# A change to a kernel

A Trainium2 kernel in raw Bass. Each change is traced through the code before it is run; then its result is given, and at the end why.

## The inputs

From the reference program:

~~~python
kernel_name = 'mk_seq_preln_d1_jaxref_r4_b1bb38'
~~~

The reference program's inputs, by name, type and shape:

~~~text
L0_attn_q_x: float32 [4, 2048, 256]
L0_attn_ln1_w: float32 [256]
L0_attn_ln1_b: float32 [256]
L0_attn_wq: float32 [256, 256]
L0_attn_bq: float32 [256]
L0_attn_wk: float32 [256, 256]
L0_attn_bk: float32 [256]
L0_attn_wv: float32 [256, 256]
L0_attn_bv: float32 [256]
L0_attn_wo: float32 [256, 256]
L0_attn_bo: float32 [256]
L0_attn_ln2_w: float32 [256]
L0_attn_ln2_b: float32 [256]
L0_attn_fc_w: float32 [256, 1024]
L0_attn_fc_b: float32 [1024]
L0_attn_proj_w: float32 [1024, 256]
L0_attn_proj_b: float32 [256]
L0_ffn_gate_w: float32 [8, 256]
L0_ffn_gate_b: float32 [8]
L0_ffn_expert_w: float32 [8, 256, 256]
L0_ffn_expert_b: float32 [8, 256]
~~~

## The kernel

This version passes the check below. Parts that the changes do not touch are left out, as marked.

~~~python
import numpy as np
from contextlib import ExitStack
import concourse.bass as bass
from concourse import mybir
BATCH, SEQ, D = 4, 2048, 256
H, HD = 16, 16
MLP = 4 * D
E = 8
TOP = 2
P = 128
NC = D // P
NM = MLP // P
T = 512
SUB = T // P
TILES = BATCH * SEQ // T
PER_BATCH = SEQ // T
RING = 4
XRING = 4
X2RING = 1
SLOTS = 4
NQ = 4
QT = T // NQ
HALF = QT // 2
TB = 2
TA = 2 * TB
BLOCK = TA * H
KG = HALF // (2 * TA)
ROUNDS = 4
TERMS = ((0, 0), (1, 0), (0, 1))
EPS = 1e-5
DEN_EPS = 1e-6
LAG = {"L": 0, "DS": 0, "D1": 0, "X": 0, "DV": 0, "DQ": 0, "DK": 0, "K0": 1, "K1": 1, "VL": 1, "VT": 1, "B0": 1, "Y": 2, "N": 2, "A2": 2, "R": 2, "YB": 2, "SA": 2, "N0": 2,
       "H": 2, "J7": 3, "JA": 3, "XS": 4, "J2": 4, "Z": 4, "E": 4, "F1": 7, "F3": 7, "F4": 7, "FX": 7, "XL": 7, "F2": 7}
FULL = ["L", "XS", "VL", "K0", "M1", "J2", "Y", "M2", "K1", "DS", "M3", "Z", "D1", "N0", "M4", "XL", "X", "J7", "JA", "YB", "E", "VT", "N", "DV", "A2",
        "DQ", "R", "DK", "F1", "H", "F3", "F4", "SA", "B0", "FX", "F2"]
HEAD = ["L", "XS", "VL", "K0", "M1", "J2", "Y", "M2", "K1", "DS", "M3", "Z", "D1", "N0", "M4", "XL", "E", "X", "J7", "JA", "YB", "G", "VT", "N", "DV", "A2",
        "DQ", "R", "DK", "F1", "H", "F3", "F4", "SA", "B0", "FX", "F2"]
def of_round(r):
    return "BC" if r[0] == "M" else r[0], int(r[1]) - 1
def rounds(name):
    out = {}
    for r in range(ROUNDS):
        c, b = {
            "pw_full0": (1, 0), "pw_free0": (1, 0), "pw_full1": (1, 0), "pw_free1": (1, 0), "rest_ready": (2, 0),
            "sa_full0": (0, r % 2 == 0), "sa_free0": (0, r % 2 == 0), "sa_full1": (0, r % 2 == 0), "sa_free1": (0, r % 2 == 0),
            "sc_full": (0, r == 1), "sc_free": (0, r == 1),
            "nd_out": (0, 16 * (r % 2)), "num_in0": (0, 48 * (r == 1)), "num_in1": (0, 48 * (r == ROUNDS - 1)),
        }[name]
        out.update({f"B{r + 1}": int(b), f"C{r + 1}": int(c), f"M{r + 1}": int(b) + int(c)})
    return out
INC = {
    "sa_full0": {"X": 1, "DV": 1, "DK": 1, **rounds("sa_full0")}, "sa_free0": {"X": 1, "DV": 1, "DK": 1, **rounds("sa_free0")},
    "sa_full1": {"X": 1, "DV": 1, "DK": 1, **rounds("sa_full1")}, "sa_free1": {"X": 1, "DV": 1, "DK": 1, **rounds("sa_free1")},
    "sb_full0": {"E": 1, "A2": 1, "F1": 1}, "sb_free0": {"E": 1, "A2": 1, "F1": 1}, "sb_full1": {"E": 1, "A2": 1, "F1": 1}, "sb_free1": {"E": 1, "A2": 1, "F1": 1},
    "pw_full0": {"W1": 1, "WS": 1, "VT": 1, "DQ": 1, "H": 1, "G": 1, **rounds("pw_full0")},
    "pw_free0": {"W1": 1, "WS": 1, "VT": 1, "DQ": 1, "H": 1, "G": 1, **rounds("pw_free0")},
    "pw_full1": {"VT": 1, "DQ": 1, "H": 1, **rounds("pw_full1")},
    "pw_free1": {"VT": 1, "DQ": 1, "H": 1, **rounds("pw_free1")},
    "sc_full": {"B0": 1, **rounds("sc_full")}, "sc_free": {"B0": 1, **rounds("sc_free")},
    "pj_full0": {"J7": 1, "F3": 1, "F2": 1}, "pj_free0": {"JA": 1, "F3": 1, "F2": 1},
    "pj_full1": {"J7": 1, "F3": 1, "F2": 1}, "pj_free1": {"JA": 1, "F3": 1, "F2": 1},
    "x_in": {"L": 16},
    "x2_out": {"XS": 16}, "x2_in": {"XL": 16},
    "var_ready": {"DS": 1, "A2": 1}, "rstd_ready": {"DS": 1, "A2": 1},
# ... lines 65 to 79 left out
    "x_sum": {"P": 1, "FX": 2 * E},
    "choice_ready": {"G": 1}, "chosen_in": {"P": 16, "G": 64},
    "pool_chain": {"YB": 1},
}
PARTS = {"DQ": (0, NC), "DK": (NC, 2 * NC), "DV": (2 * NC, 3 * NC)}
class Place:
    def __init__(self, stage, i, base, rates):
        self.stage, self.i, self.base, self.rates = stage, i, base, rates
        self.t = i - LAG[stage] if stage in LAG else None
    def at(self, name, more=0):
        value = self.base.get(name, 0) + more
        for index, rate in self.rates:
            if rate.get(name, 0):
                value = index * rate[name] + value
        return value
def total(stages):
    out = {}
    for name, by in INC.items():
        out[name] = sum(by.get(s, 0) for s in stages)
    return out
def plus(a, b, times=1):
    return {k: a.get(k, 0) + times * b.get(k, 0) for k in INC}
def walk(eng, run):
    base = total(["P"])
    def stages(names, i, rates):
        nonlocal base
        for s in names:
            run(Place(s, i, base, rates))
            base = plus(base, total([s]))
    def loop(lo, hi, names):
        nonlocal base
        rate = total(names)
        at = base
        with eng.Fori(0, hi - lo) as k:
            stages(names, k + lo, [(k, rate)])
        base = plus(at, rate, hi - lo)
    first = ["L", "DS", "D1", "X", "DV", "DQ", "DK"]
    second = ["K0", "K1", "VL", "VT", "B0"]
    late = ["XS", "J2", "Z", "E"]
    last = ["XL", "F1", "F3", "F4", "FX", "F2"]
    def without(names, *out):
        return [s for s in names if s not in out]
    stages(["DS"], 0, [])
    stages(["L"], 1, [])
    stages(["D1", "W1", "X", "DV", "DQ", "DK"], 0, [])
    stages(["DS", "D1", "VL", "K0", "K1", "X", "DV", "DQ", "DK", "WS", "VT", "B0"], 1, [])
    stages([s.replace("M", "B") for s in without(FULL, "J7", "JA", *late, *last)], 2, [])
    stages(without(FULL, *late, *last), 3, [])
    loop(4, 7, without(FULL, *last))
    at, rate, head = base, total(FULL), total(HEAD)
    epoch = plus(head, rate, PER_BATCH - 1)
    with eng.Fori(0, 2) as e:
        stages(HEAD, e * PER_BATCH + 7, [(e, epoch)])
        with eng.Fori(0, PER_BATCH - 1) as k:
            stages(FULL, e * PER_BATCH + k + 8, [(e, epoch), (k, rate)])
    base = plus(at, epoch, 2)
    stages(HEAD, 15, [])
    stages(without(FULL, *first), 16, [])
    stages(without(FULL, *first, *second), 17, [])
    stages(["XS", "C1", "J2", "C2", "Z", "C3", "C4", "XL", "J7", "JA", "E", "F1", "F3", "F4", "FX", "F2"], 18, [])
    stages(["XS", "J2", "Z", "XL", "E", "G", "F1", "F3", "F4", "FX", "F2"], 19, [])
    loop(20, 23, last)
def build(nc, x, wqkv, wo, fcw, pjw, gw, ew, eb, cols, rows, ident_d, mask_d, out):
    f32 = mybir.dt.float32
    f32r = mybir.dt.float32r
    ALU = mybir.AluOpType
    ACT = mybir.ActivationFunctionType
    AX = mybir.AxisListType.X
    ctx = ExitStack()
    with ctx:
        def sb(name, shape, dt=f32):
            return ctx.enter_context(nc.sbuf_tensor(name, shape, dt))
        def sem(name):
            return ctx.enter_context(nc.semaphore(name))
# ... lines 154 to 160 left out
        NCOL = 4 * NC + 3 * NC + NM
# ... lines 162 to 197 left out
        fqk = sb("fqk", [P, 2 * NC, T])
        kq = sb("kq", [P, 2, 2, H * HALF])
        kd, qd = kq[:, 0], kq[:, 1]
        vb = sb("vb", [P, 2 * NQ * KG, 2 * HD])
        vd = sb("vd", [P, H * HALF])
        am = sb("am", [P, NQ, 512])
        expb, relub = am[:, 0:2], am[:, 2:4]
        nd = sb("nd", [P, NC + 2, T])
        ot = sb("ot", [P, H, QT])
        w_x = nd[:, NC + 1].rearrange("p (c d) -> p c d", c=NC)
        num, den = nd[:, 0:NC], nd[:, NC]
        x1 = sb("x1", [P, SUB, D])
        pb128 = sb("pb128", [P, NC, P])
# ... lines 211 to 219 left out
        choice_i = ctx.enter_context(nc.sbuf_tensor("choice_i", [P, 4], mybir.dt.int32))
        ps = ctx.enter_context(nc.psum_tensor("ps", [P, NQ, 512], f32))
        sa, sb2 = [ps[:, n] for n in range(2)], [ps[:, 2 + n] for n in range(2)]
        pw = [ctx.enter_context(nc.psum_tensor(f"pw{n}", [P, 512], f32))[:, :] for n in range(2)]
        pj = [ctx.enter_context(nc.psum_tensor(f"pj{n}", [P, 512], f32)) for n in range(2)]
        qk_dram = [nc.dram_tensor(f"scratch_{n}", (2, 4 * NQ, D, HALF // 2), f32, kind="Internal").ap() for n in "qk"]
        x2_dram = nc.dram_tensor("scratch_x2", (TILES, P, SUB, D), f32, kind="Internal").ap()
        v_dram = nc.dram_tensor("scratch_v", (D, T), f32, kind="Internal").ap()
        nd_dram = nc.dram_tensor("scratch_nd", (NQ, 2 * HD, H, QT), f32, kind="Internal").ap()
        S = {name: sem(name) for name in INC}
# ... lines 230 to 232 left out
        x0_in = sem("x0_in")
        split_done = sem("split_done")
        x_t = x.rearrange("(n s p) d -> n p s d", s=SUB, p=P)
        out_t = out.rearrange("(n s p) d -> n p s d", s=SUB, p=P)
        block = ctx.enter_context(nc.Block())
        held = sem("held")
        def waiter(eng, own=False):
            def wait(name, value):
                if not isinstance(value, int) or value > 0:
                    eng.wait_ge(S[name], value)
                    if own and not isinstance(value, int):
                        eng.sem_inc(held, 1)
            return wait
        def qk_bank(j):
            return (pw[j], f"pw_full{j}") if j < NC else (sa[j % NC], f"sa_full{j % NC}")
        def more_chosen(eng):
            return eng.value_load(choice_i[0:1, TOP:TOP + 1], min_val=0, max_val=1)
        @block.sync
        def _(sp):
            wait = waiter(sp, own=True)
            sp.dma_start(x_sb[:, 0], x_t[0]).then_inc(x0_in, 16)
            for n, (dst, src) in enumerate([
                (ident[:, :], ident_d), (col[:, :], cols), (w_qkv[:, :, :, :], wqkv), (row[:, :], rows),
                (mask[:, :], mask_d), (w_fc32, fcw), (w_o32, wo), (w_pj32, pjw),
                (w_g[:, :, :], gw),
            ]):
                sp.dma_start(dst, src).then_inc(w_in[n], 16)
            def run(p):
                at = p.at
# ... lines 262 to 269 left out
                if p.stage == "XL":
                    wait("x2_out", at("x2_out"))
                    wait("out_stored", at("out_stored"))
                    sp.dma_start(out_sb[:, :, :], x2_dram[p.t]).then_inc(S["x2_in"], 16)
                if p.stage in ("DQ", "DK"):
                    for n, c in ((0, "q"),) if p.stage == "DQ" else ((1, "k"),):
                        for m in range(NC):
                            wait("f_ready", at("f_ready", m + 1))
                            sp.dma_start(qk_dram[n][p.t % 2].rearrange("u (c p) t -> c p u t", p=P)[m],
                                         fqk[:, NC * n + m].rearrange("p (u t) -> p u t", t=HALF // 2)
                                         ).then_inc(S[f"{c}_out"], 16)
                if p.stage == "VL":
                    wait("v_out", at("v_out"))
                    for u in range(2):
                        wait(f"pw_full{u}", at(f"pw_full{u}"))
                    if isinstance(p.t, int) and p.t == 0:
                        sp.wait_ge(const_done, 4)
                    src = v_dram.rearrange("(h d) (j b v t) -> j b v d h t", d=HD, j=NQ, b=2, v=2)
                    for j in range(NQ):
                        for b in range(2):
                            for v in range(2):
                                sp.dma_start(vd[2 * j + b::2 * NQ].rearrange("p (v h t) -> p v h t", v=2, h=H)[:, v],
# ... lines 292 to 312 left out
                if p.stage == "FX":
                    wait("choice_ready", at("choice_ready"))
                    more = more_chosen(sp)
                    with sp.If(more > 0):
                        with sp.Fori(0, E) as e:
                            sp.wait_ge(S["x_sum"], at("x_sum", 2 * e))
                            sp.sem_inc(held, 1)
                            sp.dma_start(w_x, ew[:, e]).then_inc(S["xw_in"], 16)
                            sp.dma_start(b_e[:, TOP], eb[:, e]).then_inc(S["xw_in"], 16)
                    with sp.Else():
                        sp.sem_inc(S["xw_in"], 32 * E)
                if p.stage == "F2":
                    for u in range(2):
                        wait(f"pj_free{u}", at(f"pj_free{u}", 1))
                    sp.dma_start(out_t[p.t], out_sb[:, :, :]).then_inc(S["out_stored"], 16)
            walk(sp, run)
            sp.wait_ge(S["out_stored"], 16 * (TILES + 1))
        @block.gpsimd
        def _(pool):
            wait = waiter(pool)
            nc.gpsimd.memset(mhalf[:, :], -0.5).then_inc(const_done, 1)
            nc.gpsimd.memset(vd[:, :], 0.0).then_inc(const_done, 1)
            nc.gpsimd.memset(vb[:, :, :], 1.0).then_inc(const_done, 1)
            nc.gpsimd.memset(held_act[:, :], 0.0).then_inc(const_done, 1)
            nc.gpsimd.memset(zero[:, :], 0.0).then_inc(const_done, 1)
            for j in range(NQ):
                nc.gpsimd.memset(den_eps[32 * j:32 * (j + 1)], DEN_EPS).then_inc(const_done, 1)
                pool.wait_ge(const_done, 6 + 2 * j)
                nc.gpsimd.memset(den_eps[32 * j:32 * j + HD], 0.0).then_inc(const_done, 1)
            pool.wait_ge(const_done, 5 + 2 * NQ)
            pool.wait_ge(w_in[3], 16)
            pool.sem_inc(S["s_ready"], 1)
            pool.sem_inc(S["acc_ready"], 1)
            pool.sem_inc(S["out_stored"], 16)
            for name in ("x_mm", "x_ge", "x_sum"):
                pool.sem_inc(S[name], 1)
            pool.sem_inc(S["xw_in"], 16)
            pool.sem_inc(S["chosen_in"], 16)
            def rows_of(lo):
                return row[:, lo:lo + D].unsqueeze(1).broadcast_to([P, SUB, D])
            def run(p):
                at = p.at
                if p.stage == "DS":
                    wait("var_ready", at("var_ready", 1))
                    nc.gpsimd.tensor_tensor(rs1[:, p.t % RING], var2[:, :, :],
                                            mhalf[:, :].rearrange("p (a s) -> p a s", a=2), ALU.pow).then_inc(S["rstd_ready"], 1)
                if p.stage == "YB":
                    wait("y_ready", at("y_ready"))
                    for u in range(2):
                        wait(f"pj_free{u}", at(f"pj_free{u}"))
                    nc.gpsimd.tensor_tensor(x1[:, :, :], x1[:, :, :], rows_of(0), ALU.add).then_inc(S["yb_ready"], 1)
                    slot = x_sb[:, p.t % XRING]
                    nc.gpsimd.tensor_tensor(slot, slot, rows_of(D), ALU.add).then_inc(S["pool_chain"], 1)
                if p.stage == "A2":
                    wait("var_ready", at("var_ready", 1))
                    nc.gpsimd.tensor_tensor(rs[:, :], var2[:, 0], mhalf[:, 0:SUB], ALU.pow).then_inc(S["rstd_ready"], 1)
                if p.stage == "SA":
                    slot = x_sb[:, p.t % XRING]
                    wait("h_ready", at("h_ready"))
                    wait("acc_ready", at("acc_ready"))
                    wait("pool_chain", at("pool_chain"))
                    pool.sem_inc(held, 1)
                    nc.gpsimd.tensor_tensor(slot, slot, x1[:, :, :], ALU.add).then_inc(S["s_ready"], 1)
                if p.stage == "J2":
                    wait("varz_ready", at("varz_ready", 1))
                    nc.gpsimd.tensor_tensor(rsz[:, :], varz[:, :], mhalf[:, 0:SUB], ALU.pow).then_inc(S["rstdz_ready"], 1)
            walk(pool, run)
        @block.scalar
        def _(act):
            wait = waiter(act)
            act.wait_ge(fold_done, 1)
            act.wait_ge(const_done, 5 + 2 * NQ)
            def run(p):
                at = p.at
                if p.stage == "X":
                    wait("rest_ready", at("rest_ready"))
                    wait("acc_ready", at("acc_ready"))
                    for c in range(NC):
                        wait(f"sa_full{c}", at(f"sa_full{c}", 1))
# ... lines 392 to 446 left out
                if p.stage == "G":
# ... lines 448 to 453 left out
                    for n in range(TOP):
                        e = act.value_load(choice_i[0:1, n:n + 1], min_val=0, max_val=E - 1)
                        act.dma_start(w_e[:, n], ew[:, e]).then_inc(S["chosen_in"], 16)
                        act.dma_start(b_e[:, n], eb[:, e]).then_inc(S["chosen_in"], 16)
                if p.stage in ("F1", "F3"):
                    if p.stage == "F3":
                        nc.scalar.activation(held_act[:, 1:2], held_act[:, 0:1], ACT.Gelu)
                    e = 0 if p.stage == "F1" else 1
                    if e == 0:
                        wait("v_out", at("v_out"))
                    wait("chosen_in", at("chosen_in"))
                    wait("acc_ready", at("acc_ready", -NC * e))
                    for m in range(NC):
                        name, bank = (("sb", sb2[m]), ("pj", pj[m][:, :]))[e]
                        wait(f"{name}_full{m}", at(f"{name}_full{m}", 1))
                        nc.scalar.activation((ge, ge3)[e][:, m], bank, ACT.Gelu,
                                             bias=b_e[:, e, m:m + 1]).then_inc(S[f"{name}_free{m}"], 1)
                if p.stage == "FX":
                    more = more_chosen(act)
                    with act.If(more > 0):
                        wait("acc_ready", at("acc_ready"))
                        wait("v_out", at("v_out"))
                        with act.Fori(0, E) as e:
                            for m in range(NC):
                                act.wait_ge(S["x_mm"], at("x_mm", 2 * e + m + 1))
                                nc.scalar.activation(ge[:, m], pj[m][:, :], ACT.Gelu,
                                                     bias=b_e[:, TOP, m:m + 1]).then_inc(S["x_ge"], 1)
                    with act.Else():
                        act.sem_inc(S["x_ge"], 2 * E)
            walk(act, run)
        @block.vector
        def _(dve):
            wait = waiter(dve)
            def run(p):
                at = p.at
                links = [0]
                def link(ins):
                    links[0] += 1
                    ins.then_inc(S["dve_chain"], 1)
                    wait("dve_chain", at("dve_chain", links[0]))
                def transposed(*banks):
                    for name in banks:
                        wait(name, at(name))
                def hold():
                    nc.vector.memset(held_at[:, :], 0.0)
                def stats(src, into):
                    hold()
                    for s in range(SUB):
                        last = nc.vector.bn_stats(stat[:, s], src[:, s])
                    link(last)
                    hold()
                    for s in range(SUB):
                        last = nc.vector.bn_aggr(into[:, s], stat[:, s])
                    link(last)
                def normed(dst, src, mean, rstd):
                    for s in range(SUB):
                        last = nc.vector.tensor_scalar(dst[:, s], src[:, s], mean(s), rstd(s), ALU.subtract, ALU.mult)
                    return last
                if p.stage in ("DS", "D1", "Y"):
                    slot = p.t % XRING
                    m1 = mv1[:, p.t % RING]
                    r1 = rs1[:, p.t % RING]
                if p.stage == "DS":
                    if isinstance(p.t, int) and p.t == 0:
                        dve.wait_ge(x0_in, 16)
                    wait("x_in", at("x_in"))
                    stats(x_sb[:, slot], mv)
                    nc.vector.tensor_copy(m1, mv[:, :, :])
                    nc.vector.tensor_scalar(var2[:, 0], mv[:, :, 1], 1.0 + EPS, EPS * EPS, ALU.mult, ALU.add)
                    nc.vector.tensor_scalar(var2[:, 1], mv[:, :, 1], EPS, None, ALU.add).then_inc(S["var_ready"], 1)
                if p.stage == "D1":
                    wait("rstd_ready", at("rstd_ready"))
                    transposed("sa_full0", "sa_full1")
                    normed(xhat, x_sb[:, slot], lambda s: m1[:, s, 0:1], lambda s: r1[:, 0, s:s + 1]).then_inc(S["xhat_ready"], 1)
                if p.stage == "W1":
                    dve.wait_ge(w_in[1], 16)
                    dve.wait_ge(const_done, 4)
                    wait("pw_full0", at("pw_full0", 1))
                    nc.vector.tensor_tensor(b_qkv, b_qkv, pw[0][:, 0:3 * NC], ALU.add).then_inc(S["pw_free0"], 1)
# ... lines 533 to 538 left out
                    nc.vector.tensor_tensor(b_fc, b_fc, pw[0][:, 0:NM], ALU.add).then_inc(S["pw_free0"], 1)
# ... lines 540 to 551 left out
                if p.stage in ("DQ", "DK"):
                    c = p.stage[1].lower()
                    wait(f"{c}_out", at(f"{c}_out"))
                    for j in range(*PARTS[p.stage]):
# ... lines 556 to 558 left out
                        nc.vector.scalar_tensor_tensor(fqk[:, j], expb[:, j % 2], 1.0, relub[:, j % 2],
                                                       ALU.min, ALU.add).then_inc(S["f_ready"], 1)
                def masked():
                    wait("sc_full", at("sc_full", 1))
                    for j in range(NQ):
                        last = nc.vector.tensor_tensor(am[:, j].rearrange("p (k n) -> p k n", n=BLOCK),
                                                       ps[:, j].rearrange("p (k n) -> p k n", n=BLOCK),
                                                       mask[:, 0:BLOCK].unsqueeze(1).broadcast_to([P, KG, BLOCK]), ALU.mult)
                    last.then_inc(S["sc_free"], 1)
                if p.stage == "B0":
                    wait("f_ready", at("f_ready"))
                    masked()
                elif p.stage[0] in "BCM":
                    parts, r = of_round(p.stage)
                    for u in range(2):
                        if "C" in parts:
                            m = 2 * r + u
                            wait(f"pw_free{u}", at(f"pw_free{u}", 1))
                            nc.vector.tensor_tensor(hidden[:, m % SLOTS, 1], gelub[:, u], hidden[:, m % SLOTS, 0].bitcast(f32),
                                                    ALU.subtract).then_inc(S["rest_ready"], 1)
# ... lines 579 to 585 left out
                def divided(half):
                    def part(tile):
                        return tile.rearrange("p c (j b t) -> p c j b t", j=NQ, b=2)[:, :, :, half]
                    d = part(nd[:, NC:NC + 1])[:, 0]
                    wait(f"num_in{half}", at(f"num_in{half}"))
                    link(nc.vector.reciprocal(d, d))
                    for c in range(NC):
                        n = part(num)[:, c]
                        last = nc.vector.tensor_tensor(n, n, d, ALU.mult)
                    link(last)
# ... lines 596 to 618 left out
                if p.stage == "JA":
# ... lines 620 to 623 left out
                    for u in range(2):
                        wait(f"pj_full{u}", at(f"pj_full{u}"))
                        nc.vector.tensor_tensor(x2[:, 2 * u:2 * u + 2], pj[u][:, :].rearrange("p (s d) -> p s d", d=D),
                                                x_sb[:, p.t % XRING, 2 * u:2 * u + 2], ALU.add).then_inc(S[f"pj_free{u}"], 1)
                if p.stage == "J2":
                    x2 = x2_sb[:, p.t % X2RING]
                    for u in range(2):
                        wait(f"pj_free{u}", at(f"pj_free{u}"))
                    stats(x2, mvz)
                    nc.vector.tensor_scalar(varz[:, :], mvz[:, :, 1], EPS, None, ALU.add).then_inc(S["varz_ready"], 1)
                if p.stage == "Z":
                    x2 = x2_sb[:, p.t % X2RING]
                    wait("rstdz_ready", at("rstdz_ready"))
                    transposed("pw_full0", "pw_full1")
                    normed(z, x2, lambda s: mvz[:, s, 0:1], lambda s: rsz[:, s:s + 1]).then_inc(S["z_ready"], 1)
                if p.stage == "G":
                    for c in range(NC):
                        wait(f"sb_free{c}", at(f"sb_free{c}"))
                    link(nc.vector.reduce_sum(gs[:, 0:NC], pooled[:, :, :], AX))
                    for c in range(NC):
                        last = nc.vector.tensor_copy(pb128[:, c], gs[:, c:c + 1].broadcast_to([P, P]))
                    last.then_inc(S["pool_ready"], 1)
                    wait("pw_full0", at("pw_full0", 1))
                    link(nc.vector.scalar_tensor_tensor(g8[:, LOGIT], pw[0][:, 0:E], 1.0 / SEQ, row[:, 2 * D:2 * D + E],
                                                        ALU.mult, ALU.add))
                    nc.vector.memset(held_at[:, :], 0.0).then_inc(S["pw_free0"], 1)
                    link(nc.vector.max(g8[:, TOP8], g8[:, LOGIT]))
                    nc.vector.tensor_scalar(g8[:, SHIFTED], g8[:, LOGIT], g8[:, TOP8, 0:1], None,
# ... lines 652 to 670 left out
                        last = nc.vector.scalar_tensor_tensor(g8[:, ONE + n], g8[:, RANK], g8[:, RANK8, n:n + 1],
                                                              g8[:, GATE], ALU.is_equal, ALU.mult)
                    link(last)
                    nc.vector.reduce_sum(gtop[:, :], g8[:, ONE:ONE + TOP], AX).then_inc(S["gate_ready"], 1)
                if p.stage == "F1":
                    wait("gate_ready", at("gate_ready"))
                    for m in range(NC):
                        wait(f"sb_free{m}", at(f"sb_free{m}", 1))
                        nc.vector.tensor_scalar(acc[:, m], ge[:, m], gtop[:, 0:1], None, ALU.mult).then_inc(S["acc_ready"], 1)
                if p.stage == "F4":
                    for m in range(NC):
                        wait(f"pj_free{m}", at(f"pj_free{m}"))
                        wait("acc_ready", at("acc_ready", m))
                        nc.vector.scalar_tensor_tensor(acc[:, m], ge3[:, m], gtop[:, 1:2], acc[:, m],
                                                       ALU.mult, ALU.add).then_inc(S["acc_ready"], 1)
                if p.stage == "FX":
                    more = more_chosen(dve)
                    with dve.If(more > 0):
                        with dve.Fori(0, E) as e:
                            for m in range(NC):
                                dve.wait_ge(S["x_ge"], at("x_ge", 2 * e + m + 1))
                                nc.vector.scalar_tensor_tensor(acc[:, m], ge[:, m], g8[:, REST, bass.ds(e, 1)], acc[:, m],
                                                               ALU.mult, ALU.add).then_inc(S["x_sum"], 1)
                    with dve.Else():
                        dve.sem_inc(S["x_sum"], 2 * E)
                if p.stage == "F2":
                    wait("x2_in", at("x2_in"))
                    for u in range(2):
                        wait(f"pj_full{u}", at(f"pj_full{u}", 1))
                        o = out_sb[:, 2 * u:2 * u + 2]
                        nc.vector.tensor_tensor(o, pj[u][:, :].rearrange("p (s d) -> p s d", d=D), o,
                                                ALU.add).then_inc(S[f"pj_free{u}"], 1)
            walk(dve, run)
        @block.tensor
        def _(pe):
            wait = waiter(pe)
            for n in range(3):
                pe.wait_ge(w_in[n], 16)
            features_copied = []
            def run(p):
                at = p.at
                def empty(name, *more):
                    for c in range(2):
                        wait(f"{name}_free{c}", at(f"{name}_free{c}", *more))
                def transposed(bank, src, c):
                    for s in range(SUB):
                        last = nc.tensor.transpose(bank[:, P * s:P * (s + 1)], src[:, s, P * c:P * (c + 1)], ident[:, :])
                    return last
                def transposes(name, banks, src):
                    for c in range(NC):
                        wait(f"{name}_free{c}", at(f"{name}_free{c}"))
                        transposed(banks[c], src, c).then_inc(S[f"{name}_full{c}"], 1)
                def expert(bank, w, m):
                    for c in range(NC):
                        last = nc.tensor.matmul(bank, w[:, c, P * m:P * (m + 1)], zT[:, p.t % RING, c],
                                                start=(c == 0), stop=(c == NC - 1))
                    return last
# ... lines 728 to 765 left out
                def scores(b):
                    wait("sc_free", at("sc_free"))
                    for k in range(KG):
                        for v in range(2):
                            for j in range(NQ):
                                rows = slice(32 * j, 32 * j + HD)
                                cols = slice(BLOCK * KG * v + k, BLOCK * KG * (v + 1), KG)
                                last = nc.tensor.matmul(ps[BLOCK * v:BLOCK * (v + 1), j, BLOCK * k:BLOCK * (k + 1)],
                                                        kd[rows, b, cols], qd[rows, b, cols], start=True, stop=True)
                    last.then_inc(S["sc_full"], 1)
                def weighted(b):
                    wait("sc_free", at("sc_free"))
                    pe.sem_inc(held, 1)
                    for k in range(KG):
                        for v in range(2):
                            rows = slice(BLOCK * v, BLOCK * (v + 1))
                            cols = slice(BLOCK * k, BLOCK * (k + 1))
                            for j in range(NQ):
                                last = nc.tensor.matmul(sa[v][32 * j:32 * j + 32, cols], vb[rows, KG * (2 * j + b) + k],
                                                        am[rows, j, cols], start=True, stop=True)
                            if k == KG - 1:
                                last.then_inc(S[f"sa_full{v}"], 1)
                def down(m):
                    for u in range(2):
                        if m == 0:
                            wait(f"pj_free{u}", at(f"pj_free{u}"))
                    for n, (a, b) in enumerate(TERMS):
                        for u in range(2):
                            for s in range(2):
                                lo = P * (2 * u + s)
                                end = m == NM - 1 and n == len(TERMS) - 1 and s == 1
                                last = nc.tensor.matmul(pj[u][:, D * s:D * (s + 1)], hidden[:, m % SLOTS, a, lo:lo + P], w_pj[:, b, m],
                                                        start=(m == 0 and n == 0 and s == 0), stop=end)
                            if end:
                                last.then_inc(S[f"pj_full{u}"], 1)
                def up(m):
                    bank = m % 2
                    wait(f"pw_free{bank}", at(f"pw_free{bank}"))
                    if m == 0:
                        wait("h_round", at("h_round"))
                        for c in range(NC):
                            wait(f"pw_free{c}", at(f"pw_free{c}"))
                    order = [(a, b, c) for a, cb in ((0, (0, 1)), (1, (0,))) for c in range(NC) for b in cb]
                    for n, (a, b, c) in enumerate(order):
                        last = nc.tensor.matmul(pw[bank], w_fc[:, b, c, P * m:P * (m + 1)], hT[:, a, c],
                                                start=(n == 0), stop=(n == len(order) - 1))
                    last.then_inc(S[f"pw_full{bank}"], 1)
# ... lines 813 to 837 left out
                        wait("rest_ready", at("rest_ready", 1))
                        down(2 * r)
                if p.stage == "J7":
                    wait("rest_ready", at("rest_ready"))
                    down(NM - 1)
                if p.stage == "A2":
                    if isinstance(p.t, int) and p.t == 0:
                        pe.wait_ge(split_done, 6)
                    wait("attnT_ready", at("attnT_ready"))
                    for u in range(2):
                        wait(f"sb_free{u}", at(f"sb_free{u}"))
                        for s in range(2):
                            for c in range(NC):
# ... lines 851 to 862 left out
                if p.stage == "G":
                    wait("pool_ready", at("pool_ready", 1))
                    wait("pw_free0", at("pw_free0"))
                    for c in range(NC):
                        last = nc.tensor.matmul(pw[0][:, 0:E], pb128[:, c], w_g[:, c], start=(c == 0), stop=(c == NC - 1))
                    last.then_inc(S["pw_full0"], 1)
                if p.stage in ("F1", "F3"):
                    wait("chosen_in", at("chosen_in"))
                    e, name, banks = (0, "sb", sb2) if p.stage == "F1" else (1, "pj", [bank[:, :] for bank in pj])
                    for m in range(NC):
                        wait(f"{name}_free{m}", at(f"{name}_free{m}"))
                        expert(banks[m], w_e[:, e], m).then_inc(S[f"{name}_full{m}"], 1)
                if p.stage == "FX":
                    more = more_chosen(pe)
                    with pe.If(more > 0):
                        empty("pj")
                        pe.sem_inc(held, 1)
                        with pe.Fori(0, E) as e:
                            pe.wait_ge(S["xw_in"], at("xw_in", 32 * e + 32))
                            pe.wait_ge(S["x_sum"], at("x_sum", 2 * e))
                            for m in range(NC):
                                expert(pj[m][:, :], w_x, m).then_inc(S["x_mm"], 1)
                        wait("x_sum", at("x_sum", 2 * E))
                    with pe.Else():
                        pe.sem_inc(S["x_mm"], 2 * E)
                if p.stage == "F2":
                    wait("acc_ready", at("acc_ready"))
                    for u in range(2):
                        wait(f"pj_free{u}", at(f"pj_free{u}"))
                        for s in range(2):
                            for m in range(NC):
                                lo = P * (2 * u + s)
                                last = nc.tensor.transpose(pj[u][:, D * s + P * m:D * s + P * (m + 1)],
                                                           acc[:, m, lo:lo + P], ident[:, :])
                        last.then_inc(S[f"pj_full{u}"], 1)
            walk(pe, run)
def kernel(**inputs):
    import concourse.bacc as bacc
    from concourse.bass_utils import run_bass_kernel_spmd
    get = {k.replace("L0_", ""): np.asarray(v) for k, v in inputs.items()}
    def chunks(w):
        return np.moveaxis(w.reshape(-1, P, *w.shape[1:]), 1, 0)
    def heads_inner(w):
        return np.swapaxes(w.reshape(*w.shape[:-1], H, HD), -1, -2).reshape(w.shape)
    arrays = {
        "x": get["attn_q_x"].reshape(BATCH * SEQ, D),
        "wqkv": np.stack([chunks(heads_inner(get["attn_wq"])), chunks(heads_inner(get["attn_wk"])), chunks(get["attn_wv"])], 1),
        "wo": chunks(get["attn_wo"].reshape(H, HD, D).transpose(1, 0, 2).reshape(D, D)),
        "fcw": chunks(get["attn_fc_w"]),
        "pjw": chunks(get["attn_proj_w"]),
        "gw": chunks(get["ffn_gate_w"].T),
        "ew": np.stack([chunks(w.T) for w in get["ffn_expert_w"]], 1),
        "eb": np.stack([chunks(b) for b in get["ffn_expert_b"]], 1),
        "cols": np.concatenate([chunks(heads_inner(get[n]) if n in ("attn_bq", "attn_bk") else get[n]) for n in (
            "attn_ln1_w", "attn_ln1_b", "attn_ln2_w", "attn_ln2_b", "attn_bq", "attn_bk", "attn_bv", "attn_fc_b")], 1),
        "rows": np.tile(np.concatenate([get["attn_bo"], get["attn_proj_b"], get["ffn_gate_b"],
                                         np.arange(E, 0, -1, dtype=np.float32)])[None], (P, 1)),
        "ident": np.eye(P, dtype=np.float32),
        "mask": (np.arange(P)[:, None] % (2 * TB) == np.arange(P)[None] % (2 * TB)).astype(np.float32),
    }
    nc = bacc.Bacc("TRN2", target_bir_lowering=False, num_devices=1)
    maps, args = {}, []
    for name, a in arrays.items():
        a = np.ascontiguousarray(a)
        maps[f"in_{name}"] = a
        args.append(nc.dram_tensor(f"in_{name}", a.shape, mybir.dt.from_np(a.dtype), kind="ExternalInput").ap())
    out = nc.dram_tensor("out", (BATCH * SEQ, D), mybir.dt.float32, kind="ExternalOutput").ap()
    build(nc, *args, out)
    r = run_bass_kernel_spmd(nc, [maps], core_ids=[0])
    return r.results[0]["out"].reshape(BATCH, SEQ, D)
~~~

## The check

Each version is built for the chip and then run in the instruction-level simulator with its race detector on. The run must end, and the outputs must be finite and agree with the reference within bounds. A version can fail by a data race, a semaphore race, a deadlock, NaN or inf, wrong values, a read of memory that it has not written, or a refusal by the build. The simulator fills memory that was never written with NaN and refuses most reads of bytes that still belong to an earlier tile.

## Change 1, to the kernel above

~~~diff
--- before.py
+++ after.py
@@ -29,12 +29,38 @@
 TERMS = ((0, 0), (1, 0), (0, 1))
 EPS = 1e-5
 DEN_EPS = 1e-6
-LAG = {"L": 0, "DS": 0, "D1": 0, "X": 0, "DV": 0, "DQ": 0, "DK": 0, "K0": 1, "K1": 1, "VL": 1, "VT": 1, "B0": 1, "Y": 2, "N": 2, "A2": 2, "R": 2, "YB": 2, "SA": 2, "N0": 2,
-       "H": 2, "J7": 3, "JA": 3, "XS": 4, "J2": 4, "Z": 4, "E": 4, "F1": 7, "F3": 7, "F4": 7, "FX": 7, "XL": 7, "F2": 7}
-FULL = ["L", "XS", "VL", "K0", "M1", "J2", "Y", "M2", "K1", "DS", "M3", "Z", "D1", "N0", "M4", "XL", "X", "J7", "JA", "YB", "E", "VT", "N", "DV", "A2",
-        "DQ", "R", "DK", "F1", "H", "F3", "F4", "SA", "B0", "FX", "F2"]
-HEAD = ["L", "XS", "VL", "K0", "M1", "J2", "Y", "M2", "K1", "DS", "M3", "Z", "D1", "N0", "M4", "XL", "E", "X", "J7", "JA", "YB", "G", "VT", "N", "DV", "A2",
-        "DQ", "R", "DK", "F1", "H", "F3", "F4", "SA", "B0", "FX", "F2"]
+LAG = {"L": 0, "DS": 0, "D1": 0, "X": 0, "DV": 0, "DQ": 0, "DK": 0, "K0": 1, "K1": 1, "VL": 1, "VT": 1, "B0": 1,
+       "Y": 2, "YB": 2, "N0": 2, "N": 2, "A2": 2, "R": 2, "SA": 2, "H": 2, "J7": 3, "JA": 3, "XS": 4, "J2": 4, "Z": 4, "E": 4,
+       "XL": 7, "F1": 7, "F3": 7, "F4": 7, "FX": 7, "F2": 7}
+TAIL = ["DV", "DQ", "DK", "A2", "F1", "R", "F3", "F4", "SA", "H", "B0", "FX", "F2"]
+HEAD_TAIL = ["XL", "E", "X", "J7", "JA", "YB", "G", "VT", "N", *TAIL]
+FULL_TAIL = ["XL", "X", "J7", "JA", "YB", "E", "VT", "N", *TAIL]
+MERGED = ["L", "XS", "VL", "K0", "M1", "J2", "Y", "M2", "K1", "DS", "Z", "M3", "D1", "M4", "N0"]
+EARLY = ["L", "VL", "K0", "M1", "Y", "M2", "K1", "DS", "M3", "D1", "M4", "N0", "X", "J7", "JA", "YB", "VT", "N",
+         "DV", "DQ", "A2", "R", "DK", "SA", "B0", "H"]
+def experts(t):
+    return [f"F1:{t}", f"F3:{t}", f"F4:{t}", f"FX:{t}"]
+def iterations():
+    yield 0, ["DS:0", "L:1", "D1", "W1", "X", "DV", "DQ", "DK"]
+    yield 1, ["DS", "D1", "VL", "K0", "K1", "X", "DV", "DQ", "DK", "L:2", "WS", "VT", "B0"]
+    yield 2, ["VL", "K0", "DS", "D1", "Y", "B1", "X", "B2", "K1", "DV", "B3", "B4", "N0", "DQ", "DK", "YB", "VT", "N",
+              "A2", "R", "SA", "B0", "H"]
+    yield 3, EARLY
+    for i in range(4, 7):
+        yield i, [
+            s for t in EARLY for s in {"L": ["L", "XS"], "Y": ["J2", "Y"], "M3": ["Z", "M3"], "YB": ["YB", "E"]}.get(t, [t])]
+    for i in range(7, TILES):
+        yield i, MERGED + (HEAD_TAIL if i % PER_BATCH == PER_BATCH - 1 else FULL_TAIL)
+    yield 16, ["XS", "VL", "K0", "M1", "J2", "Y", "M2", "K1", "Z", "M3", "M4", "N0", "XL", "J7", "JA", "YB", "E", "VT", "N",
+               "F1", "F3", "F4", "A2", "R", "SA", "B0", "H", "FX", "F2"]
+    yield 17, ["XS", "M1", "J2", "Y", "M2", "Z", "M3", "M4", "N0", "XL", "J7", "JA", "YB", "E", "N",
+               "F1", "F3", "F4", "A2", "R", "SA", "H", "FX", "F2"]
+    yield 18, ["XS", "C1", "J2", "C2", "Z", "C3", "C4", "XL:11", "J7", "JA", "E", "XS:15", "J2:15", "F1:11", "Z:15", "F3:11",
+               "F4:11", "FX:11", "E:15", "F2:11", "G:15", "XL:12"]
+    yield 19, experts(12)
+    for t in range(13, TILES):
+        yield t + 7, [f"F1:{t}", f"F2:{t - 1}", f"XL:{t}", *experts(t)[1:]]
+    yield 23, ["F2:15"]
 def of_round(r):
     return "BC" if r[0] == "M" else r[0], int(r[1]) - 1
 def rounds(name):
@@ -51,11 +77,11 @@
 INC = {
     "sa_full0": {"X": 1, "DV": 1, "DK": 1, **rounds("sa_full0")}, "sa_free0": {"X": 1, "DV": 1, "DK": 1, **rounds("sa_free0")},
     "sa_full1": {"X": 1, "DV": 1, "DK": 1, **rounds("sa_full1")}, "sa_free1": {"X": 1, "DV": 1, "DK": 1, **rounds("sa_free1")},
-    "sb_full0": {"E": 1, "A2": 1, "F1": 1}, "sb_free0": {"E": 1, "A2": 1, "F1": 1}, "sb_full1": {"E": 1, "A2": 1, "F1": 1}, "sb_free1": {"E": 1, "A2": 1, "F1": 1},
-    "pw_full0": {"W1": 1, "WS": 1, "VT": 1, "DQ": 1, "H": 1, "G": 1, **rounds("pw_full0")},
-    "pw_free0": {"W1": 1, "WS": 1, "VT": 1, "DQ": 1, "H": 1, "G": 1, **rounds("pw_free0")},
-    "pw_full1": {"VT": 1, "DQ": 1, "H": 1, **rounds("pw_full1")},
-    "pw_free1": {"VT": 1, "DQ": 1, "H": 1, **rounds("pw_free1")},
+    "sb_full0": {"E": 1, "A2": 1}, "sb_free0": {"E": 1, "A2": 1}, "sb_full1": {"E": 1, "A2": 1}, "sb_free1": {"E": 1, "A2": 1},
+    "pw_full0": {"W1": 1, "WS": 1, "VT": 1, "DQ": 1, "F1": 1, "H": 1, "G": 1, **rounds("pw_full0")},
+    "pw_free0": {"W1": 1, "WS": 1, "VT": 1, "DQ": 1, "F1": 1, "H": 1, "G": 1, **rounds("pw_free0")},
+    "pw_full1": {"VT": 1, "DQ": 1, "F1": 1, "H": 1, **rounds("pw_full1")},
+    "pw_free1": {"VT": 1, "DQ": 1, "F1": 1, "H": 1, **rounds("pw_free1")},
     "sc_full": {"B0": 1, **rounds("sc_full")}, "sc_free": {"B0": 1, **rounds("sc_free")},
     "pj_full0": {"J7": 1, "F3": 1, "F2": 1}, "pj_free0": {"JA": 1, "F3": 1, "F2": 1},
     "pj_full1": {"J7": 1, "F3": 1, "F2": 1}, "pj_free1": {"JA": 1, "F3": 1, "F2": 1},
@@ -83,62 +109,20 @@
 }
 PARTS = {"DQ": (0, NC), "DK": (NC, 2 * NC), "DV": (2 * NC, 3 * NC)}
 class Place:
-    def __init__(self, stage, i, base, rates):
-        self.stage, self.i, self.base, self.rates = stage, i, base, rates
-        self.t = i - LAG[stage] if stage in LAG else None
+    def __init__(self, name, i, base, names):
+        self.stage, _, t = name.partition(":")
+        self.i, self.base = i, base
+        self.t = int(t) if t else i - LAG[self.stage] if self.stage in LAG else None
+        self.sum_pending = self.stage in ("F1", "F2") and names[0].startswith("F1") and names[1].startswith("F2")
     def at(self, name, more=0):
-        value = self.base.get(name, 0) + more
-        for index, rate in self.rates:
-            if rate.get(name, 0):
-                value = index * rate[name] + value
-        return value
-def total(stages):
-    out = {}
-    for name, by in INC.items():
-        out[name] = sum(by.get(s, 0) for s in stages)
-    return out
-def plus(a, b, times=1):
-    return {k: a.get(k, 0) + times * b.get(k, 0) for k in INC}
-def walk(eng, run):
-    base = total(["P"])
-    def stages(names, i, rates):
-        nonlocal base
-        for s in names:
-            run(Place(s, i, base, rates))
-            base = plus(base, total([s]))
-    def loop(lo, hi, names):
-        nonlocal base
-        rate = total(names)
-        at = base
-        with eng.Fori(0, hi - lo) as k:
-            stages(names, k + lo, [(k, rate)])
-        base = plus(at, rate, hi - lo)
-    first = ["L", "DS", "D1", "X", "DV", "DQ", "DK"]
-    second = ["K0", "K1", "VL", "VT", "B0"]
-    late = ["XS", "J2", "Z", "E"]
-    last = ["XL", "F1", "F3", "F4", "FX", "F2"]
-    def without(names, *out):
-        return [s for s in names if s not in out]
-    stages(["DS"], 0, [])
-    stages(["L"], 1, [])
-    stages(["D1", "W1", "X", "DV", "DQ", "DK"], 0, [])
-    stages(["DS", "D1", "VL", "K0", "K1", "X", "DV", "DQ", "DK", "WS", "VT", "B0"], 1, [])
-    stages([s.replace("M", "B") for s in without(FULL, "J7", "JA", *late, *last)], 2, [])
-    stages(without(FULL, *late, *last), 3, [])
-    loop(4, 7, without(FULL, *last))
-    at, rate, head = base, total(FULL), total(HEAD)
-    epoch = plus(head, rate, PER_BATCH - 1)
-    with eng.Fori(0, 2) as e:
-        stages(HEAD, e * PER_BATCH + 7, [(e, epoch)])
-        with eng.Fori(0, PER_BATCH - 1) as k:
-            stages(FULL, e * PER_BATCH + k + 8, [(e, epoch), (k, rate)])
-    base = plus(at, epoch, 2)
-    stages(HEAD, 15, [])
-    stages(without(FULL, *first), 16, [])
-    stages(without(FULL, *first, *second), 17, [])
-    stages(["XS", "C1", "J2", "C2", "Z", "C3", "C4", "XL", "J7", "JA", "E", "F1", "F3", "F4", "FX", "F2"], 18, [])
-    stages(["XS", "J2", "Z", "XL", "E", "G", "F1", "F3", "F4", "FX", "F2"], 19, [])
-    loop(20, 23, last)
+        return self.base[name] + more
+def walk(run):
+    base = {name: by.get("P", 0) for name, by in INC.items()}
+    for i, names in iterations():
+        for name in names:
+            place = Place(name, i, base, names)
+            run(place)
+            base = {sem: value + INC[sem].get(place.stage, 0) for sem, value in base.items()}
 def build(nc, x, wqkv, wo, fcw, pjw, gw, ew, eb, cols, rows, ident_d, mask_d, out):
     f32 = mybir.dt.float32
     f32r = mybir.dt.float32r
@@ -236,12 +220,10 @@
         out_t = out.rearrange("(n s p) d -> n p s d", s=SUB, p=P)
         block = ctx.enter_context(nc.Block())
         held = sem("held")
-        def waiter(eng, own=False):
+        def waiter(eng):
             def wait(name, value):
-                if not isinstance(value, int) or value > 0:
+                if value > 0:
                     eng.wait_ge(S[name], value)
-                    if own and not isinstance(value, int):
-                        eng.sem_inc(held, 1)
             return wait
         def qk_bank(j):
             return (pw[j], f"pw_full{j}") if j < NC else (sa[j % NC], f"sa_full{j % NC}")
@@ -249,7 +231,7 @@
             return eng.value_load(choice_i[0:1, TOP:TOP + 1], min_val=0, max_val=1)
         @block.sync
         def _(sp):
-            wait = waiter(sp, own=True)
+            wait = waiter(sp)
             sp.dma_start(x_sb[:, 0], x_t[0]).then_inc(x0_in, 16)
             for n, (dst, src) in enumerate([
                 (ident[:, :], ident_d), (col[:, :], cols), (w_qkv[:, :, :, :], wqkv), (row[:, :], rows),
@@ -282,7 +264,7 @@
                     wait("v_out", at("v_out"))
                     for u in range(2):
                         wait(f"pw_full{u}", at(f"pw_full{u}"))
-                    if isinstance(p.t, int) and p.t == 0:
+                    if p.t == 0:
                         sp.wait_ge(const_done, 4)
                     src = v_dram.rearrange("(h d) (j b v t) -> j b v d h t", d=HD, j=NQ, b=2, v=2)
                     for j in range(NQ):
@@ -325,7 +307,7 @@
                     for u in range(2):
                         wait(f"pj_free{u}", at(f"pj_free{u}", 1))
                     sp.dma_start(out_t[p.t], out_sb[:, :, :]).then_inc(S["out_stored"], 16)
-            walk(sp, run)
+            walk(run)
             sp.wait_ge(S["out_stored"], 16 * (TILES + 1))
         @block.gpsimd
         def _(pool):
@@ -376,7 +358,7 @@
                 if p.stage == "J2":
                     wait("varz_ready", at("varz_ready", 1))
                     nc.gpsimd.tensor_tensor(rsz[:, :], varz[:, :], mhalf[:, 0:SUB], ALU.pow).then_inc(S["rstdz_ready"], 1)
-            walk(pool, run)
+            walk(run)
         @block.scalar
         def _(act):
             wait = waiter(act)
@@ -464,7 +446,7 @@
                     wait("chosen_in", at("chosen_in"))
                     wait("acc_ready", at("acc_ready", -NC * e))
                     for m in range(NC):
-                        name, bank = (("sb", sb2[m]), ("pj", pj[m][:, :]))[e]
+                        name, bank = (("pw", pw[m]), ("pj", pj[m][:, :]))[e]
                         wait(f"{name}_full{m}", at(f"{name}_full{m}", 1))
                         nc.scalar.activation((ge, ge3)[e][:, m], bank, ACT.Gelu,
                                              bias=b_e[:, e, m:m + 1]).then_inc(S[f"{name}_free{m}"], 1)
@@ -480,7 +462,7 @@
                                                      bias=b_e[:, TOP, m:m + 1]).then_inc(S["x_ge"], 1)
                     with act.Else():
                         act.sem_inc(S["x_ge"], 2 * E)
-            walk(act, run)
+            walk(run)
         @block.vector
         def _(dve):
             wait = waiter(dve)
@@ -514,7 +496,7 @@
                     m1 = mv1[:, p.t % RING]
                     r1 = rs1[:, p.t % RING]
                 if p.stage == "DS":
-                    if isinstance(p.t, int) and p.t == 0:
+                    if p.t == 0:
                         dve.wait_ge(x0_in, 16)
                     wait("x_in", at("x_in"))
                     stats(x_sb[:, slot], mv)
@@ -634,7 +616,7 @@
                 if p.stage == "Z":
                     x2 = x2_sb[:, p.t % X2RING]
                     wait("rstdz_ready", at("rstdz_ready"))
-                    transposed("pw_full0", "pw_full1")
+                    transposed("pw_full0", "pw_full1", "sb_full0", "sb_full1")
                     normed(z, x2, lambda s: mvz[:, s, 0:1], lambda s: rsz[:, s:s + 1]).then_inc(S["z_ready"], 1)
                 if p.stage == "G":
                     for c in range(NC):
@@ -674,8 +656,10 @@
                     nc.vector.reduce_sum(gtop[:, :], g8[:, ONE:ONE + TOP], AX).then_inc(S["gate_ready"], 1)
                 if p.stage == "F1":
                     wait("gate_ready", at("gate_ready"))
+                    for u in range(2):
+                        wait(f"pj_full{u}", at(f"pj_full{u}", int(p.sum_pending)))
                     for m in range(NC):
-                        wait(f"sb_free{m}", at(f"sb_free{m}", 1))
+                        wait(f"pw_free{m}", at(f"pw_free{m}", 1))
                         nc.vector.tensor_scalar(acc[:, m], ge[:, m], gtop[:, 0:1], None, ALU.mult).then_inc(S["acc_ready"], 1)
                 if p.stage == "F4":
                     for m in range(NC):
@@ -700,7 +684,7 @@
                         o = out_sb[:, 2 * u:2 * u + 2]
                         nc.vector.tensor_tensor(o, pj[u][:, :].rearrange("p (s d) -> p s d", d=D), o,
                                                 ALU.add).then_inc(S[f"pj_free{u}"], 1)
-            walk(dve, run)
+            walk(run)
         @block.tensor
         def _(pe):
             wait = waiter(pe)
@@ -775,7 +759,6 @@
                     last.then_inc(S["sc_full"], 1)
                 def weighted(b):
                     wait("sc_free", at("sc_free"))
-                    pe.sem_inc(held, 1)
                     for k in range(KG):
                         for v in range(2):
                             rows = slice(BLOCK * v, BLOCK * (v + 1))
@@ -841,7 +824,7 @@
                     wait("rest_ready", at("rest_ready"))
                     down(NM - 1)
                 if p.stage == "A2":
-                    if isinstance(p.t, int) and p.t == 0:
+                    if p.t == 0:
                         pe.wait_ge(split_done, 6)
                     wait("attnT_ready", at("attnT_ready"))
                     for u in range(2):
@@ -868,7 +851,7 @@
                     last.then_inc(S["pw_full0"], 1)
                 if p.stage in ("F1", "F3"):
                     wait("chosen_in", at("chosen_in"))
-                    e, name, banks = (0, "sb", sb2) if p.stage == "F1" else (1, "pj", [bank[:, :] for bank in pj])
+                    e, name, banks = (0, "pw", pw) if p.stage == "F1" else (1, "pj", [bank[:, :] for bank in pj])
                     for m in range(NC):
                         wait(f"{name}_free{m}", at(f"{name}_free{m}"))
                         expert(banks[m], w_e[:, e], m).then_inc(S[f"{name}_full{m}"], 1)
@@ -886,7 +869,7 @@
                     with pe.Else():
                         pe.sem_inc(S["x_mm"], 2 * E)
                 if p.stage == "F2":
-                    wait("acc_ready", at("acc_ready"))
+                    wait("acc_ready", at("acc_ready", -NC if p.sum_pending else 0))
                     for u in range(2):
                         wait(f"pj_free{u}", at(f"pj_free{u}"))
                         for s in range(2):
@@ -895,7 +878,7 @@
                                 last = nc.tensor.transpose(pj[u][:, D * s + P * m:D * s + P * (m + 1)],
                                                            acc[:, m, lo:lo + P], ident[:, :])
                         last.then_inc(S[f"pj_full{u}"], 1)
-            walk(pe, run)
+            walk(run)
 def kernel(**inputs):
     import concourse.bacc as bacc
     from concourse.bass_utils import run_bass_kernel_spmd
~~~

### Trace

1. The diff, in order.
 - `LAG` keeps its values. `FULL` and `HEAD` become `MERGED`, `EARLY` and two tails, and `iterations()` lists i = 0..23, with names such as `F1:12` that fix the tile.
 - `INC`: stage F1 leaves `sb_full/free` and joins `pw_full/free` 0 and 1.
 - `Place` takes t from the name and gains `sum_pending`. `walk` is plain Python with integer bases, and no `Fori` surrounds the stages.
 - `waiter` loses `own`, and `weighted` loses its `held` increment.
 - ACT, DVE and PE F1 use `pw`. DVE F1 also waits on `pj_full`.
 - DVE Z adds waits on `sb_full0/1`.
 - PE F2 subtracts NC from `acc_ready` when `sum_pending` is set.

2. Tile coverage. L: tile 0 comes by `x0_in`, L:1 is in i=0, L:2 in i=1, then 3..15 follow once each (`EARLY`, `MERGED`). F1: i=7..17 give tiles 0..10, i=18 gives 11, i=19 gives 12, i=20..22 give 13..15. F2: 0..11 through i=18, then 12, 13, 14 in i=20..22 and 15 in i=23. XS, J2, Z and E: 0..13 in i=4..17, then 14 and 15 in i=18. G falls at i=7, 11, 15 and at `G:15`. There are 16 F2 stores plus the initial 16, which matches `16 * (TILES + 1)`.

3. Can L:2 satisfy DS:1's wait? In i=1, DS has base `x_in` = 16, from L:1. L:2 increments the same semaphore. SP issues L:2 after its DK of tile 1, which waits for `f_ready` values that follow from DS:1. The two loads therefore cannot mix counts at that wait. DS:2 waits for 32.

4. F1 in the `pw` banks. Each F1 adds one `pw_full` and one `pw_free` per bank. PE waits `pw_free{m}` at base (DQ drained), ACT waits `pw_full{m}` at base+1 and increments `pw_free{m}`, and DVE waits base+1 before it reads `ge`. H follows in the same tail and its base counts F1. Names, banks and table agree. Both banks are 512 fp32, and the ACT read of PSUM is legal.

5. Is `acc` safe at i=20, `["F1:13","F2:12","XL:13",...]`? DVE F1:13 overwrites `acc`, which PE F2:12 must transpose first. Both F1 and F2 get `sum_pending`. DVE F1 waits `pj_full` at base+1, which is F2:12's increment. PE F2's base contains F1:13's two `acc_ready` increments, and `-NC` leaves the value after F4:12. If FX ran, PE already waited for `x_sum`.
 A cycle? PE F1:13 needs `pw_free` only, PE F2:12 needs F4:12 and drained `pj`, then DVE F1:13 runs. ACT F1:13 needs `acc_ready` at F4:12. No cycle appears. F3:13 waits on `pj_free` including F2:12.

6. i=19 is `F1:12, F3:12, F4:12, FX:12`, so `names[1]` is not F2 and the flag is false. F2:11 ran in i=18, and F1 waits `pj_full` at base, which covers it. In i=23 the only name is `F2:15`. Does `names[1]` go out of range? For F2, `names[0].startswith("F1")` is False and stops the test first.

7. The `zT` ring, RING 4. E:15 writes slot 3, and F1:11, F3:11 and FX:11 read slot 3. In i=18 E:15 stands after FX:11. Its transposes sit behind those matmuls on PE, and the Trainium skill's TensorE page says matmuls complete in program order. The copy into `zT` follows a transpose. In a usual trip, i=10, E writes slot 2 and F reads slot 3.

8. `z` in i=18. Z:15 overwrites `z` after E:14's PE transposes into `sb`. In the usual trips `pw_full` of intervening rounds proves PE progress, and here no round lies between. The added `sb_full0/1` waits carry E:14's counts. J2:15 waits `pj_free` at base, including JA:15. `mvz` is overwritten after Z:14 on the same engine, and that wait, which includes JA:15 behind Z:14, covers Z:14's reads.

9. G:15 in i=18 replaces the choice and `w_e`. F1:11, F3:11 and FX:11 precede it. DVE F2:11 waits for PE F2:11, which follows PE's expert work. SP's `value_load` in FX:11 is not shown ordered by that chain. The initial increments on `xw_in` and `x_mm` suggest waits in the omitted G lines, but those lines are not printed.

10. `out_sb`. XL:12 in i=18 waits `out_stored` with F2:11 counted. XL:13 follows F2:12 in the list and waits its store. DVE F2:12 waits `x2_in` of XL:12 only, which is right because XL:13 cannot begin before F2:12's store.

11. i=2: `B1, X, B2, K1, DV, B3`. X is now between `weighted(0)` and scores. `weighted(0)` waits `sc_free`, so the earlier masked read is finished. Then B2's scores fill `ps` banks 0..3 and DVE `masked` reads them, ending in `sc_free`. DV next writes `sa`, banks 0 and 1. Does it wait for that read? `sa_free` has no B2 increment. In the former order B3's `weighted`, with `wait("sc_free")`, always stood between. The PE body of DV and of the rounds is omitted, so no printed line shows or denies the wait. The PSUM page makes two engines on one bank a collision, so this remains an open risk.

12. Removed `held` increments. No printed line waits on `held`. All waits now take integers outside FX, where `at("x_mm", 2*e+m+1)` is still an expression passed to `wait_ge` directly, not to the `value > 0` test. PE's final `x_sum` wait uses `2 * E`, an integer.

13. DV, DQ, DK and A2 are reordered in the tails. Every engine walks the same list and bases are recomputed at each place, so counts stay consistent. Scores at B0 use the `sb` banks too. A2 drains there before B0 as formerly, and F1 no longer occupies them.

14. Weighing. The new accesses on printed lines close: `acc` by `pj_full` base+1, `z` by `sb_full`, and `pw` by its counts. The riskiest access is DV writing `sa` after B2 in i=2, whose guard cannot be seen; a failure would most likely be a data race. No certain fault follows from printed lines, so the forecast is a pass with moderate confidence.

Verdict before the run: it passes the check (chance of passing: 68 in 100).

### Result

The version failed with a data race.

~~~text
PsumBankConflict: PSUM bank conflict (core 0): DVE READ(ps) and the earlier PE WRITE(ps) both use PSUM bank 0, partitions 0-31, and nothing orders them: the earlier instruction is PE instruction #278 and engine DVE is only synchronized with PE instructions through #276.
Prior Instruction I-8104 :  PE Matmult out=[dt.float32@ps_set:[[2048, 128], [1, 512]]] in=[dt.float32@xhT_set+512:[[1024, 128], [1, 512]], dt.float32@w_qkv_set+1280:[[1536, 128], [1, 128]]] start_tensor_calc=False stop_tensor_calc=True tile_size=(128, 128) tile_position=(0, 0)  update:S[sa_full0]++1
Current Instruction I-4568 : DVE TensorTensor wait:S[sc_full]>=2 out=[dt.float32@am_set:[[2048, 128], [1, 512]]] in=[dt.float32@ps_set:[[2048, 128], [1, 512]], dt.float32@mask_set:[[128, 128], [0, 8], [1, 64]]] op=AluOpType.mult 
~~~

## Trying a fix

Step 11 found it: PE #278 is `DV` of i=2 writing bank 0, bumping `sa_full0`; DVE's `sc_full` >= 2 read is B2's `masked`, synchronized only through #276. `DV` must follow `sc_free`; B3's `weighted` supplies that wait, so `DV` belongs behind it. Other printed lists already comply.

~~~diff
--- before.py
+++ after.py
@@ -44,5 +44,5 @@
     yield 0, ["DS:0", "L:1", "D1", "W1", "X", "DV", "DQ", "DK"]
     yield 1, ["DS", "D1", "VL", "K0", "K1", "X", "DV", "DQ", "DK", "L:2", "WS", "VT", "B0"]
-    yield 2, ["VL", "K0", "DS", "D1", "Y", "B1", "X", "B2", "K1", "DV", "B3", "B4", "N0", "DQ", "DK", "YB", "VT", "N",
+    yield 2, ["VL", "K0", "DS", "D1", "Y", "B1", "X", "B2", "K1", "B3", "B4", "DV", "N0", "DQ", "DK", "YB", "VT", "N",
               "A2", "R", "SA", "B0", "H"]
     yield 3, EARLY
~~~

PE now passes B3's wait on `sc_free` before `DV` writes bank 0 or 1, so B2's mask read is over. All engines walk the same list and the bases follow it, so counts stay matched. `DV` now also has to wait for B3's drain of `sa`, likely by its `sa_free` base. Remaining risks are `X` ahead of B2's scores and the reuse of the choice by `G:15`, both resting on left-out waits. Chance of passing: 77 in 100.

The patched version passed the check.

The pass bears out the reordering: the patch cures the fault, for `DV` in i=2 now stands behind B3's wait on `sc_free`. It goes further than needed, past B4 as well; `X` keeps its early place. The waits that the forecast assumes for `DV` on `sa_free`, for `X` and for `G:15` are guesses at left-out lines; the patched version was not run on a chip.

## Why change 1 failed

Where one engine writes a PSUM bank and quadrant that another engine reads, a wait at the writer or earlier in its queue has to cover the last reader there, under whatever semaphore the reader reports. Before the change, B3's `weighted` stood between B2 and DV, and queue order on PE carried its wait over to DV. The change moved DV of i=2 ahead of B3.

A chip would be harmed. DV can overwrite scores before the mask reads them, and by the skill's PSUM page two engines in one bank and quadrant at once raise a collision and corrupt reads.

The trace in hindsight. Step 11 left its finding as "an open risk". Step 14 named it the riskiest access and still forecast a pass, in effect assuming that DV carried a guard of its own.

The printed evidence pointed the other way. The change edits no DV code, and in the old i=2 order B3 stood between B2 and DV, so DV needed no `sc_free` wait there. `INC` gives `sa_free0` and `sa_free1` nothing at B2, so the bank's own semaphore could not stand in. That made the race the likelier result.

Step 13 is true of the counts, but "counts stay consistent" says nothing about whether a count covers the last reader of a shared bank. In i=2 it did not, and the patched version needed only another place for DV, with no entry of `INC` changed.

Step 5 has a small slip: "PE F1:13 needs `pw_free` only" leaves out the printed `wait("chosen_in", at("chosen_in"))` of PE's F1. It closes no cycle, because the last increments that it counts come from G:15 in i=18.

To carry over. When stages that share PSUM banks under two semaphore names are reordered, check for each new neighbour that the writer's wait, or one that its engine passed earlier, covers the last reader under the other name. A wait in a stage that used to stand between them may have been the only guard.
